# A change to a kernel

A Trainium2 kernel in raw Bass. Each change is traced through the code before it is run; then its result is given, and at the end why.

## The inputs

The reference program's inputs, by name, type and shape:

~~~text
L0_attn_hidden_states: float32 [2, 512, 512]
L0_attn_in_proj_w: float32 [18560, 512]
L0_attn_conv_w: float32 [10240, 1, 4]
L0_attn_conv_b: float32 [10240]
L0_attn_dt_bias: float32 [128]
L0_attn_D: float32 [128]
L0_attn_norm_w: float32 [8192]
L0_attn_out_proj_w: float32 [512, 8192]
L0_ffn_w1: float32 [1376, 512]
L0_ffn_w3: float32 [1376, 512]
L0_ffn_w2: float32 [512, 1376]
L0_ffn_lora_A1: float32 [16, 512]
L0_ffn_lora_B1: float32 [1376, 16]
L0_ffn_lora_A3: float32 [16, 512]
L0_ffn_lora_B3: float32 [1376, 16]
L0_ffn_lora_A2: float32 [16, 1376]
L0_ffn_lora_B2: float32 [512, 16]
~~~

## The kernel

This version passes the check below. Parts that the changes do not touch are left out, as marked.

~~~python
import concourse.bass as bass
from concourse import mybir
from contextlib import ExitStack
P = 128
BATCH, SEQ, DM = 2, 512, 512
CHUNK = 128
NC = SEQ // CHUNK
KT = DM // P
NH, HD, NS, NG = 128, 64, 128, 8
INTER = NH * HD
GH = NH // NG
GC = GH * HD
CT = GC // P
NBLK = CT + 2
BLK_B, BLK_C = CT, CT + 1
TAPS = 4
HALF = GC // 2
HH = GH // 2
HID, RANK = 1376, 16
OT = (HID + P - 1) // P
EPS = 1e-5
DT_MIN, DT_MAX = 0.001, 100.0
NU = BATCH * NG
LAST = NU + 1
UNIT_SLICES = NBLK + CT + CT
PAR = NBLK * 5 + CT + CT
PAR_NW, PAR_D = NBLK * 5, NBLK * 5 + CT
TILE_SLICES = 4
# ... lines 29 to 35 stand in the diff
    return u % BATCH
def group_of(u):
    return u // BATCH
def table(keys):
    return {key: n + 1 for n, key in enumerate(keys)}
def step_units(t):
    return (t if t < NU else None, t - 1 if 1 <= t <= NU else None, t - 2 if 2 <= t <= LAST else None)
def step_slices(t, c):
    u, _, w = step_units(t)
    xs = [("x", u, k) for k in X_AT[c]] if u is not None else []
    gs = [("gate", w, k) for k in G_AT[c]] if w is not None else []
    out = []
    if c < 2:
        for n in range(4):
            out += xs[n:n + 1] + gs[n:n + 1]
        if w is not None and w % BATCH == 0:
            os = [("out", group_of(w), 4 * c + n) for n in range(4)]
# ... lines 53 to 60 left out
def stream():
    every = []
    for t in range(LAST + 1):
# ... lines 64 to 74 stand in the diff
PLACE = {s: n for n, s in enumerate(STREAM)}
RING = [s for s in STREAM if s[0] in ("x", "gate", "A", "w1", "w3")]
SLOT = {s: n % SW for n, s in enumerate(RING)}
def build(nc, x_in, w_stream, dt_w, f_stream, params, head_rows, const_f, out):
# ... lines 79 to 81 left out
    with ctx:
        def sb(name, shape, dt=fp32):
            return ctx.enter_context(nc.sbuf_tensor(name, shape, dt))
        def sem(name):
            return ctx.enter_context(nc.semaphore(name))
        xT_h = sb("xT_h", [P, BATCH, KT, SEQ], f32r)
        xT_l = sb("xT_l", [P, BATCH, KT, SEQ], f32r)
        acc = sb("acc", [P, BATCH, NC, DM])
        wo_h = sb("wo_h", [P, CT, 512], f32r)
        wo_l = sb("wo_l", [P, CT, 512], f32r)
# ... lines 92 to 94 left out
        x_ch = sb("x_ch", [P, 3, CT, SEQ])
# ... lines 96 to 102 left out
        ebc = sb("ebc", [P, CT, CHUNK])
# ... lines 104 to 120 left out
        bank = [ctx.enter_context(nc.psum_tensor(f"bank{n}", [P, 512], fp32)) for n in range(8)]
        YD, YO = bank[3], bank[4]
        css = nc.dram_tensor("css", [BATCH, NC, NH, CHUNK], fp32).ap()
        ecs = nc.dram_tensor("ecs", [BATCH, NC, NH, CHUNK], fp32).ap()
        gsd = nc.dram_tensor("gsd", [BATCH, P, NG, 4 * NC * GH], fp32).ap()
        s_const, s_hrow = sem("s_const"), sem("s_hrow")
        s_xin = [sem(f"s_xin{b}") for b in range(BATCH)]
        s_scr = [sem(f"s_scr{b}") for b in range(BATCH)]
        s_xres = [sem(f"s_xres{b}") for b in range(BATCH)]
        s_raw = [sem(f"s_raw{n}") for n in range(RAW)]
        s_cs, s_gs, s_par = ([sem(f"s_{what}{n}") for n in range(2)] for what in ("cs", "gs", "par"))
        s_e, s_out = sem("s_e"), sem("s_out")
        s_hi, s_lo, s_olo = sem("s_hi"), sem("s_lo"), sem("s_olo")
        n_hi = table(STREAM)
        n_lo = table(s for s in STREAM if s[0] != "out")
        n_olo = table(s for s in STREAM if s[0] == "out")
        s_use = sem("s_use")
        n_use = table(RING)
        scan = [(u, c) for u in range(NU) for c in range(NC)]
        halves = table((u, c, h) for u, c in scan for h in range(2))
        early = table((u, c, h) for u, c in scan if c + 1 < NC for h in range(2))
        late = table((u, c, h) for u, c in scan if c > 0 for h in range(2))
        s_xtr, s_ymm, s_smm = sem("s_xtr"), sem("s_ymm"), sem("s_smm")
        s_gram, s_btr, s_oh, s_ssq = sem("s_gram"), sem("s_btr"), sem("s_oh"), sem("s_ssq")
        n_xtr = n_ymm = n_oh = n_xdt = n_pm = n_exp = n_y = n_yhi = n_ylo = n_sq = halves
# ... lines 146 to 152 stand in the diff
        gates = table((u, k) for u in range(NU) for k in range(CT))
        n_gsl = n_yg = gates
# ... lines 155 to 161 stand in the diff
        n_xdec = table((u, c) for u, c in scan if c + 1 < NC)
        NORMS = table(("in", 0, "in", 1, "attn", 0, "mid", 0, "attn", 1, "mid", 1, "fin", 0, "fin", 1)[n:n + 2] for n in range(0, 16, 2))
        s_bn, s_mv, s_lne, s_lnr, s_xn = sem("s_bn"), sem("s_mv"), sem("s_lne"), sem("s_lnr"), sem("s_xn")
        s_nrm, s_x1, s_fin = sem("s_nrm"), sem("s_x1"), sem("s_fin")
        TRANS = table((("in", 0), ("in", 1), ("mid", 0), ("mid", 1)))
# ... lines 167 to 173 left out
        n_tile = table((b, o) for b in range(BATCH) for o in range(OT))
        def xp_order():
            order = []
# ... lines 177 to 183 stand in the diff
                        order += [("ssq", w, c - 2), ("out", w, O_AT[c][1])]
            for b in range(BATCH):
                order.append(("A", b, 0))
                for o in range(OT):
                    order += [("w1", b, o), ("w3", b, o)]
                    if b == 0 and o == T_MID1:
                        order += [("T", 1, kt) for kt in range(KT)]
# ... lines 191 to 194 left out
        def m_order():
            order = []
            for t in range(1, LAST + 1):
                _, v, w = step_units(t)
                for c in range(NC):
# ... lines 200 to 202 left out
                    if c >= 2 and w is not None:
                        order.append(("out", w, O_AT[c][0]))
# ... lines 205 to 209 left out
        def xp_bank(what):
            return bank[XP_AT[what] % XPB]
        def m_bank(what):
            return bank[5 + M_AT[what] % MB]
# ... lines 214 to 243 left out
        def _(sp):
            cursor = [0]
            def load_slice():
                n = cursor[0]
                kind, a, k = what = STREAM[n]
                if n >= RAW:
# ... lines 250 to 252 left out
                    else:
                        sp.wait_ge(s_lo, n_lo[before])
# ... lines 255 to 273 left out
            def load_growth(u, c):
                b, g = batch_of(u), group_of(u)
# ... lines 276 to 280 left out
                for j in range(2):
                    sp.dma_start(ebc[j * HD:(j + 1) * HD, :, :], rows[j].unsqueeze(0).to_broadcast([HD, CT, CHUNK])).then_inc(s_e, 16)
            def load_sets(u):
# ... lines 284 to 286 left out
                sp.dma_start(gs[:, u % 2, :, :].rearrange("p r h -> p (r h)"), gsd[batch_of(u), :, group_of(u), :]).then_inc(s_gs[u % 2], 16)
            def load_params(g):
                if g >= 2:
                    sp.wait_ge(s_y, n_y[2 * (g - 2) + 1, NC - 1, 1])
                    sp.wait_ge(s_olo, n_olo["out", g - 2, CT - 1])
                sp.dma_start(cpar[:, g % 2, :], params[g]).then_inc(s_par[g % 2], 16)
# ... lines 293 to 304 left out
                sp.dma_start(hrow[:, n, :], head_rows[n:n + 1, :].to_broadcast([P, NH])).then_inc(s_hrow, 16)
            load_params(0)
# ... lines 307 to 313 stand in the diff
            load_sets(0)
            load_decays(0, 0)
            def beside(t, c):
# ... lines 317 to 324 left out
                if w is not None and w % BATCH == 1 and c == 2 and group_of(w) + 2 < NG:
                    load_params(group_of(w) + 2)
            def load_until(what):
                while cursor[0] <= PLACE[what]:
                    load_slice()
            steps = [(t, c) for t in range(LAST + 1) for c in range(NC)]
            for n, (t, c) in enumerate(steps):
                before = [s for s in step_slices(*steps[n - 1]) if s[0] != "out"] if n else []
                if before:
                    load_until(RING[min(RING.index(before[-1]) + SW, len(RING) - 1)])
# ... lines 335 to 340 left out
                if t >= NU and c == 1:
                    b = t - NU
                    w = NU - 3 + b
# ... lines 344 to 351 left out
            while cursor[0] < len(STREAM):
                load_slice()
                if cursor[0] == PLACE["w2", 1, 1]:
                    store(0)
            store(1)
            sp.wait_ge(s_out, 16 * BATCH * NC)
        @block.gpsimd
        def _(pool):
            pool.memset(half_neg[:], -0.5).then_inc(s_half, 1)
            cursor = [0]
            def low(what):
                kind, a, k = what
                n = PLACE[what]
                src = raw[:, n % RAW, :]
                pool.wait_ge(s_hi, n_hi[what])
                if kind in ("x", "gate", "A", "w1", "w3"):
                    d = SLOT[what]
                    pool.tensor_tensor(sw_l[:, d, :], src, sw_h[:, d, :].bitcast(fp32), ALU.subtract).then_inc(s_lo, 1)
                elif kind == "dt":
                    pool.tensor_tensor(wo_l[:, 0, :], src, wo_h[:, 0, :].bitcast(fp32), ALU.subtract).then_inc(s_lo, 1)
                elif kind == "w2":
                    d = k % 2
                    pool.tensor_tensor(wo_l[:, d, :], src, wo_h[:, d, :].bitcast(fp32), ALU.subtract).then_inc(s_lo, 1)
                elif kind == "aux":
                    d = AUX(k)
                    pool.wait_ge(s_lo, n_lo["w3", a, k])
                    if a == 0 and k == 0:
                        pool.wait_ge(s_rstd, n_rstd[NU - 1, 1])
                    up = wo_h[32:64, d, 0:AUX_A2]
                    pool.tensor_tensor(up, raw[32:64, n % RAW, 0:AUX_A2], up.bitcast(fp32), ALU.subtract).then_inc(s_aux, 1)
                    pool.wait_ge(s_aux, n_tile[a, k])
                    a2 = wo_h[:, d, AUX_A2 + 32:AUX_A2 + 64]
# ... lines 384 to 390 stand in the diff
                    if STREAM[cursor[0]][0] != "out":
                        low(STREAM[cursor[0]])
                    cursor[0] += 1
# ... lines 394 to 404 left out
            def rstd(w, s):
                pool.wait_ge(s_rs, n_rs[w, s])
                at = slice(2 * s, 2 * s + 2)
                if w:
                    pool.wait_ge(s_acc, n_acc[w - 1, O_AT[2 + s][1]])
                pool.tensor_tensor(rst[:, 1, at], rst[:, 0, at], half_neg[:, 0:2], ALU.pow).then_inc(s_rstd, 1)
            def norm_scale(what):
                n = NORMS[what]
                pool.wait_ge(s_mv, NC * n)
                if what == ("fin", 1):
                    pool.wait_ge(s_nrm, NC)
                elif n > 1:
                    pool.wait_ge(s_xn, n - 1)
                pool.tensor_scalar(lnr[:, 0, :], mv[:, :, 1], EPS, None, ALU.add).then_inc(s_lne, 1)
                pool.wait_ge(s_lne, n)
                pool.tensor_tensor(lnr[:, 1, :], lnr[:, 0, :], half_neg[:, 0:NC], ALU.pow).then_inc(s_lnr, 1)
            def ahead_of(what):
                n = RING.index(what) + SW
                return RING[min(n, RING.index(("w3", 0, 0)))]
            def step(t, c):
                u, v, w = step_units(t)
                ring = [s for s in step_slices(t, c) if s[0] != "out"]
                if c < 2:
                    for n, s in enumerate(ring):
                        advance(ahead_of(s))
                        if n == 1 and v is not None:
                            decayed(v, c)
                else:
                    a, z = O_AT[c]
                    if w is not None:
                        y_low(w, a, 0)
                        y_low(w, a, 1)
                    for n, s in enumerate(ring):
                        advance(ahead_of(s))
                        if n == 0 and v is not None and c + 1 < NC:
                            decayed(v, c)
                    if not ring and v is not None and c + 1 < NC:
                        decayed(v, c)
                    if w is not None:
                        y_low(w, z, 0)
# ... lines 445 to 458 stand in the diff
            step(LAST, 0)
            norm_scale(("attn", 0))
            step(LAST, 1)
            norm_scale(("mid", 0))
            step(LAST, 2)
            step(LAST, 3)
            for b in range(BATCH):
                advance(("A", b, 0))
                for o in range(OT):
                    if b and o == 1:
                        norm_scale(("fin", 0))
                    advance(("w2", b, o))
                    if b == 0 and o == 2:
                        norm_scale(("attn", 1))
                    if b == 0 and o == 4:
                        norm_scale(("mid", 1))
                advance(("B2", b, 0))
                pool.wait_ge(s_lo, n_lo["B2", b, 0])
            norm_scale(("fin", 1))
        @block.scalar
        def _(act):
            cursor = [0]
            def high(what):
                kind, a, k = what
                n = PLACE[what]
                src = raw[:, n % RAW, :]
                act.wait_ge(s_raw[n % RAW], 16 * (n // RAW + 1))
                if kind in ("x", "gate", "A", "w1", "w3"):
                    r = n_use[what] - 1
                    if r >= SW:
                        act.wait_ge(s_use, n_use[RING[r - SW]])
                    act.copy(sw_h[:, SLOT[what], :], src).then_inc(s_hi, 1)
                elif kind == "out":
                    if a and k == 0:
                        act.wait_ge(s_oh, n_oh[2 * a - 1, NC - 1, 1])
                    if a == 0 and k == 0:
                        act.wait_ge(s_dtm, BATCH)
# ... lines 496 to 498 left out
                else:
                    if a == 0 and k == 0:
                        act.wait_ge(s_oh, n_oh[NU - 1, NC - 1, 1])
# ... lines 502 to 505 left out
                    else:
# ... lines 507 to 509 left out
                        elif a:
                            act.wait_ge(f_down, n_tile[a - 1, OT - 1 if (OT - 1) % 2 == k % 2 else OT - 2])
                    act.copy(wo_h[:, d, :], src).then_inc(s_hi, 1)
            def advance(what):
                while cursor[0] <= PLACE[what]:
                    high(STREAM[cursor[0]])
                    cursor[0] += 1
            def ahead_of(what):
                n = RING.index(what) + SW
                return RING[min(n, RING.index(("w3", 0, 0)))]
# ... lines 520 to 527 stand in the diff
                        act.wait_ge(s_scr[0], 48)
                        act.wait_ge(s_scr[1], 48)
                if k == BLK_B and u:
                    act.wait_ge(s_gram, u)
                    act.wait_ge(s_btr, u)
                if k == BLK_C and u >= 2:
                    act.wait_ge(s_ymm, n_ymm[u - 2, NC - 1, 1])
                act.activation(conv_of(u, k), xp_bank(("x", u, k))[:], ACT.Identity, bias=cpar[:, d, 5 * k + 4:5 * k + 5],
                               scale=cpar[:, d, 5 * k + 3:5 * k + 4]).then_inc(s_tap0, 1)
            def conv_silu(u, k):
                act.wait_ge(s_tap, n_tap[u, k, TAPS - 2])
                act.activation(conv_of(u, k), conv_of(u, k), ACT.Silu).then_inc(s_csl, 1)
# ... lines 540 to 547 left out
            def clamped(u, c, n):
                d = pair(u, c) % 2
                if n == 0:
                    act.wait_ge(s_cs[d], 16 * (pair(u, c) // 2 + 1))
                    if c == 0:
                        act.wait_ge(s_gs[u % 2], 16 * (u // 2 + 1))
                for h in range(n * GH // 4, (n + 1) * GH // 4):
                    last = act.activation(pm[:, d, h, :], pm[:, d, h, :], ACT.Relu, bias=gs[:, u % 2, R_CS + c, h:h + 1], scale=-1.0)
                last.then_inc(s_rel, 1)
            def decays(u, c):
                d = pair(u, c) % 2
                for h in range(2):
                    part = pm[:, d, h * HH:(h + 1) * HH, :]
                    act.wait_ge(s_rel, 4 * pair(u, c) + 2 * h + 2)
                    act.activation(part, part, ACT.Exp, scale=-1.0).then_inc(s_exp, 1)
# ... lines 563 to 573 left out
            def squares(w, c, h):
                if c == 0:
                    act.wait_ge(s_yg, n_yg[w, CT - 1])
# ... lines 577 to 579 left out
            def step(t, c):
# ... lines 581 to 589 left out
                for n, s in enumerate(ring):
                    if s[0] == "x":
                        first_tap(u, s[2])
                        waiting.append(s[2])
# ... lines 594 to 605 left out
                    if len(waiting) > 1:
                        conv_silu(u, waiting.pop(0))
                    if n == 4 and follows is not None:
                        decays(*follows)
                if not ring:
# ... lines 611 to 616 left out
                    if follows is not None:
                        for q in range(4):
                            clamped(*follows, q)
# ... lines 620 to 622 left out
                for k in waiting:
                    conv_silu(u, k)
                if len(ring) <= 4 and follows is not None:
                    decays(*follows)
            def token_high(what, kt, src):
                b = what[1]
                n = KT * (TRANS[what] - 1) + kt + 1
                act.wait_ge(s_tr, n)
                act.copy(xT_h[:, b, kt, :], src[:]).then_inc(s_trh, 1)
            def softplus(b):
                act.wait_ge(s_dtc, N_DTC * b + 2)
                act.activation(scratch(b, 2), scratch(b, 1), ACT.Exp, scale=-1.0).then_inc(s_sp, 1)
                act.wait_ge(s_sp, 2 * b + 1)
                act.activation(scratch(b, 3), scratch(b, 2), ACT.Ln, bias=1.0).then_inc(s_sp, 1)
            def rows(b, r):
                return sets(b)[:, :, r:r + NC, :].rearrange("p g c h -> p c g h")
            def keep_dt(b):
                act.wait_ge(s_dtc, N_DTC * b + 4)
                act.copy(rows(b, R_DT), per_chunk(scratch(b, 0))).then_inc(s_dexp, 1)
            def keep_sums(b):
                act.wait_ge(s_dtc, N_DTC * b + 6)
                act.activation(scratch(b, 3), bank[5][:], ACT.Exp).then_inc(s_dexp, 1)
                for n, r in ((2, R_DEC), (3, R_CD)):
                    act.wait_ge(s_csm, 3 * b + n)
                    act.activation(rows(b, r), per_chunk(bank[4 + n][:]), ACT.Exp).then_inc(s_dexp, 1)
# ... lines 648 to 670 stand in the diff
            def low_high(b):
                act.wait_ge(s_use, n_use["A", b, 0])
# ... lines 673 to 681 stand in the diff
                n = n_tile[b, o]
                act.wait_ge(f_up, n)
                if n > 1:
                    act.wait_ge(f_g, n - 1)
                act.activation(sg[:, 0, :], xp_bank(("w1", b, o))[:], ACT.Silu).then_inc(f_silu, 1)
                act.wait_ge(f_g, n)
                if n > YB:
                    act.wait_ge(f_down, n - YB)
# ... lines 690 to 696 stand in the diff
                        advance(("w3", b, o + 1))
                    hidden(b, o)
                    if o + 1 < OT:
                        advance(("w2", b, o + 1))
                    if b == 0 and o == T_MID1:
# ... lines 702 to 707 stand in the diff
        def _(dve):
            cursor = [0]
            def taps(u, k):
                d, dst = group_of(u) % 2, conv_of(u, k)
                src = xp_bank(("x", u, k))
                for i in range(TAPS - 1):
                    sh = i + 1
                    if i == 0:
                        dve.wait_ge(s_tap0, n_tap0[u, k])
                    else:
                        dve.wait_ge(s_tap, n_tap[u, k, i - 1])
                    w = 5 * k + (TAPS - 1 - sh)
                    dve.scalar_tensor_tensor(dst[:, sh:], src[:, 0:SEQ - sh], cpar[:, d, w:w + 1], dst[:, sh:],
                                             op0=ALU.mult, op1=ALU.add).then_inc(s_tap, 1)
            def out_low(what):
                _, g, k = what
                n = PLACE[what]
# ... lines 725 to 727 left out
            def advance(what):
                while cursor[0] <= PLACE[what]:
                    if STREAM[cursor[0]][0] == "out":
                        out_low(STREAM[cursor[0]])
                    cursor[0] += 1
            def ahead_of(what):
                n = RING.index(what) + SW
                return RING[min(n, RING.index(("w3", 0, 0)))]
# ... lines 736 to 807 left out
            def add_out(w, c):
                b, g = batch_of(w), group_of(w)
                dve.wait_ge(s_oh, n_oh[w, c, 1])
                dve.wait_ge(s_rstd, n_rstd[w, c // 2])
                if g == 0 and c == 0:
                    dve.wait_ge(s_scr[b], 48)
                scale = rst[:, 1, c:c + 1]
                if g == 0:
                    dve.tensor_scalar(acc[:, b, c, :], out_bank(w, c)[:], scale, None, ALU.mult).then_inc(s_acc, 1)
                else:
                    dve.scalar_tensor_tensor(acc[:, b, c, :], out_bank(w, c)[:], scale, acc[:, b, c, :],
                                             op0=ALU.mult, op1=ALU.add).then_inc(s_acc, 1)
            def pending(t, c):
                if c in (0, 3):
                    w = t - 2 if c else t - 3
                    if 0 <= w < NU:
                        return w, O_AT[2][1] if c else O_AT[3][1]
                return None
# ... lines 826 to 832 stand in the diff
                        mask_base(v)
                    with_dt(v, c)
                    scores(v, c)
                if c < 2:
                    seen = 0
                    for n, s in enumerate(ring):
                        if s[0] == "x":
                            taps(u, s[2])
                        else:
                            gated(w, s[2])
                        advance(ahead_of(s))
# ... lines 844 to 850 left out
                else:
                    if len(ring) > 0:
                        taps(u, ring[0][2])
                    if w is not None:
                        reduced(w, O_AT[c][0])
                    if v is not None:
                        y_half(v, c, 0)
                    if len(ring) > 1:
                        taps(u, ring[1][2])
                    if w is not None:
                        reduced(w, O_AT[c][1])
# ... lines 862 to 883 left out
            def token_low(what, kt, src):
                b = what[1]
                n = KT * (TRANS[what] - 1) + kt + 1
                dve.wait_ge(s_trh, n)
                dve.tensor_tensor(xT_l[:, b, kt, :], src[:], xT_h[:, b, kt, :].bitcast(fp32), ALU.subtract).then_inc(s_trl, 1)
            def every(n):
# ... lines 890 to 892 left out
            def step_sizes(b):
                z, za = scratch(b, 0), scratch(b, 1)
                if b == 0:
                    dve.wait_ge(s_hrow, 32)
                dve.wait_ge(s_dtm, b + 1)
                dve.tensor_tensor(by_chunk(z), by_chunk(bank[4][:]), every(0), ALU.add).then_inc(s_dtc, 1)
                dve.wait_ge(s_dtc, N_DTC * b + 1)
                dve.scalar_tensor_tensor(za, z, -1.0, z, op0=ALU.mult, op1=ALU.max).then_inc(s_dtc, 1)
            def step_clip(b):
                z, dA = scratch(b, 0), scratch(b, 1)
                dve.wait_ge(s_sp, 2 * b + 2)
                dve.scalar_tensor_tensor(z, z, 0.0, scratch(b, 3), op0=ALU.max, op1=ALU.add).then_inc(s_dtc, 1)
                dve.wait_ge(s_dtc, N_DTC * b + 3)
                dve.tensor_scalar(z, z, DT_MIN, DT_MAX, ALU.max, ALU.min).then_inc(s_dtc, 1)
                dve.wait_ge(s_dtc, N_DTC * b + 4)
                dve.tensor_tensor(by_chunk(dA), by_chunk(z), every(1), ALU.mult).then_inc(s_dtc, 1)
            def keep_cumulative(b):
# ... lines 910 to 941 stand in the diff
            def attn_norm(b):
                stats(("attn", b), lambda j: acc[:, b, j, :])
# ... lines 944 to 955 left out
            def tail0(n):
                if n == 1:
                    dve.wait_ge(s_acc, n_acc[NU - 2, NC - 1])
# ... lines 959 to 961 left out
            def tail1(n):
                if n == 0:
                    mid_norm(0)
                if n == 2:
# ... lines 966 to 974 stand in the diff
                part = wo_h[64:96, LOW(b), :]
                dve.scalar_tensor_tensor(part, xp_bank(("A", b, 0))[64:96, :], 2.0, part.bitcast(fp32),
                                         op0=ALU.mult, op1=ALU.subtract).then_inc(f_lowl, 1)
# ... lines 978 to 987 left out
            def final(b):
                dve.wait_ge(f_end, b + 1)
                stats(("fin", b), lambda j: bank[3 + j][:])
                dve.wait_ge(s_lnr, NORMS["fin", b])
                for j in range(NC):
                    last = dve.tensor_scalar(x_ch[:, 1 + b, j, :], bank[3 + j][:], mv[:, j, 0:1], lnr[:, 1, j:j + 1], ALU.subtract, ALU.mult)
                    last.then_inc(s_nrm, 1)
# ... lines 995 to 1002 stand in the diff
                    hidden(b, o)
                    if b == 0 and o == 1:
                        dve.wait_ge(s_acc, n_acc[NU - 1, NC - 1])
# ... lines 1006 to 1009 left out
                    if b == 0 and o == 5:
                        mid_out(1)
# ... lines 1012 to 1017 stand in the diff
                                         op0=ALU.mult, op1=ALU.subtract).then_inc(f_s2l, 1)
                final(b)
        @block.tensor
        def _(pe):
            def xp_free(n):
# ... lines 1023 to 1025 left out
                if kind == "x":
                    pe.wait_ge(s_tap, n_tap[a, k, TAPS - 2])
                elif kind == "gate":
                    pe.wait_ge(s_gsl, n_gsl[a, k])
                elif kind == "T":
                    pe.wait_ge(s_trl, KT * (TRANS["mid", a] - 1) + k + 1)
                elif kind == "A":
# ... lines 1033 to 1061 left out
            def channels(what, b, last=True):
                xp_free(XP_AT[what])
                pe.wait_ge(s_lo, n_lo[what])
                d = SLOT[what]
                for kt in range(KT):
                    col = slice(kt * P, (kt + 1) * P)
                    mm = products3(xp_bank(what)[:], (sw_h[:, d, col], sw_l[:, d, col]), (xT_h[:, b, kt, :], xT_l[:, b, kt, :]),
                                   kt == 0, last and kt == KT - 1)
                return mm
            def project(u, k):
                channels(("x", u, k), batch_of(u)).then_inc(s_use, 1)
            def gate(w, k):
                channels(("gate", w, k), batch_of(w)).then_inc(s_use, 1)
            def gram(u):
                m_free(("gram", u))
                pe.wait_ge(s_csl, n_csl[u, BLK_C])
# ... lines 1078 to 1080 left out
            def turn_b(u):
                m_free(("btr", u))
                for c in range(NC):
                    mm = pe.transpose(m_bank(("btr", u))[:, tok(c)], b_ch[:, tok(c)], IDENT)
# ... lines 1085 to 1090 stand in the diff
            def y_half(u, c, h):
                if (u, c, h) != (0, 0, 0):
                    before = (u, c, 0) if h else (u, c - 1, 1) if c else (u - 1, NC - 1, 1)
# ... lines 1094 to 1124 left out
            def project_out(w, c):
# ... lines 1126 to 1129 left out
                for h in range(2):
                    d = (n_ylo[w, c, h] - 1) % YB
                    pe.wait_ge(s_ylo, n_ylo[w, c, h])
                    for n in range(4):
                        k = 4 * h + n
                        if c == 0 and w % BATCH == 0:
                            pe.wait_ge(s_olo, n_olo["out", group_of(w), k])
                        mm = products3(out_bank(w, c)[:], (yT_h[:, d, n, :], yT_l[:, d, n, :]), (wo_h[:, k, :], wo_l[:, k, :]),
                                       k == 0, k == CT - 1)
                    mm.then_inc(s_oh, 1)
            def step(t, c):
                u, v, w = step_units(t)
                ring = [s for s in step_slices(t, c) if s[0] != "out"]
                if v is not None:
# ... lines 1144 to 1151 stand in the diff
                    seen = 0
                    for s in ring:
                        if s[0] == "x":
                            project(u, s[2])
                        else:
                            gate(w, s[2])
                        seen += 1
                        if seen == 2 and v is not None:
                            y_half(v, c, 0)
                        if seen == min(4, len(ring)) and v is not None:
                            y_half(v, c, 1)
                            states(v, c)
                else:
                    for s in ring:
                        project(u, s[2])
                    if v is not None:
                        y_half(v, c, 0)
                    if w is not None:
                        project_out(w, O_AT[c][0])
                    if v is not None:
                        y_half(v, c, 1)
                        if c + 1 < NC:
                            states(v, c)
                    if w is not None:
                        sum_squares(w, c - 2)
                        project_out(w, O_AT[c][1])
            T_BANKS = [3, 5, 6, 7]
# ... lines 1179 to 1184 left out
            def step_products(b):
                pe.wait_ge(s_lo, n_lo["dt", 0, 0])
                if b:
                    pe.wait_ge(s_dtc, N_DTC * (b - 1) + 1)
                for j in range(NC):
                    for kt in range(KT):
                        col = slice(kt * P, (kt + 1) * P)
                        mm = products3(bank[4][:, tok(j)], (xT_h[:, b, kt, tok(j)], xT_l[:, b, kt, tok(j)]), (wo_h[:, 0, col], wo_l[:, 0, col]),
                                       kt == 0, kt == KT - 1)
                mm.then_inc(s_dtm, 1)
            def step_sums(b):
                pe.wait_ge(s_dtc, N_DTC * b + 5)
                pe.wait_ge(s_trl, KT * (b + 1))
                dA = scratch(b, 1)
                for j in range(NC):
                    mm = pe.matmul(bank[5][:, tok(j)], dA[:, tok(j)], TRI_LE, start=True, stop=True)
                mm.then_inc(s_csm, 1)
                pe.matmul(bank[6][:], TRI_GT, dA, start=True, stop=True).then_inc(s_csm, 1)
                pe.matmul(bank[7][:], ONES, dA, start=True, stop=True).then_inc(s_csm, 1)
            def step_turns(b):
                pe.wait_ge(s_dtc, N_DTC * b + 6)
                for j in range(NC):
                    mm = pe.transpose(bank[3][:, tok(j)], scratch(b, 2)[:, tok(j)], IDENT)
                mm.then_inc(s_ncm, 1)
            pe.wait_ge(s_const, 16)
# ... lines 1210 to 1249 stand in the diff
                    if n == 0:
                        pe.wait_ge(s_lo, n_lo["aux", b, o])
# ... lines 1252 to 1254 left out
            def down(b, o):
                n = n_tile[b, o]
                pe.wait_ge(f_lo, n)
                pe.wait_ge(s_lo, n_lo["w2", b, o])
                if o == 0:
# ... lines 1260 to 1262 left out
                    else:
                        pe.wait_ge(s_acc, n_acc[NU - 1, NC - 1])
                        pe.wait_ge(s_ye, n_ye[NU - 1, NC - 1, 1])
                d, y = o % 2, n % YB
                for j in range(NC):
                    products3(bank[3 + j][:], (yT_h[:, y, j, :], yT_l[:, y, j, :]), (wo_h[:, d, :], wo_l[:, d, :]), o == 0, False)
# ... lines 1269 to 1276 stand in the diff
                        down(b, o - 1)
                    if b == 0 and o == T_MID1:
# ... lines 1279 to 1284 stand in the diff
                for j in range(NC):
                    mm = pe.matmul(bank[3 + j][:], wo_h[:, S2, tok(j)], wo_h[:, B2S, :], start=False, stop=True)
                mm.then_inc(f_end, 1)
def kernel(L0_attn_hidden_states, L0_attn_in_proj_w, L0_attn_conv_w, L0_attn_conv_b, L0_attn_dt_bias, L0_attn_D,
# ... lines 1289 to 1297 left out
    def rows_of(first, count):
        return w_in[first:first + count].reshape(count, KT, P).transpose(2, 1, 0)
    def channels(g, k):
        if k < CT:
            return g * GC + k * P
        return INTER + (k - CT) * NG * NS + g * NS
    w_out = np.asarray(L0_attn_out_proj_w)
    stream_ = np.empty((NG * UNIT_SLICES, P, 512), f32)
    for g in range(NG):
        at = g * UNIT_SLICES
        for k in range(NBLK):
            stream_[at + k] = rows_of(INTER + channels(g, k), P).reshape(P, 512)
        for k in range(CT):
            c0 = g * GC + k * P
            stream_[at + NBLK + k] = rows_of(c0, P).reshape(P, 512)
            stream_[at + NBLK + CT + k] = w_out[:, c0:c0 + P].T
    dt_w = rows_of(INTER + conv_dim, NH).reshape(P, 512)
    conv_w = np.asarray(L0_attn_conv_w).reshape(conv_dim, TAPS)
# ... lines 1316 to 1331 left out
    w2, a2 = np.asarray(L0_ffn_w2), np.asarray(L0_ffn_lora_A2)
# ... lines 1333 to 1340 left out
        at = 1 + TILE_SLICES * o
# ... lines 1342 to 1363 left out
~~~

## The check

Each version is built for the chip and then run in the instruction-level simulator with its race detector on. The run must end, and the outputs must be finite and agree with the reference within bounds. A version can fail by a data race, a semaphore race, a deadlock, NaN or inf, wrong values, a read of memory that it has not written, or a refusal by the build. The simulator fills memory that was never written with NaN and refuses most reads of bytes that still belong to an earlier tile.

## Change 1, to the kernel above

~~~diff
--- before.py
+++ after.py
@@ -29,7 +29,8 @@
 FFN_SLICES = 1 + TILE_SLICES * OT + 1
 AUX_B1, AUX_B3, AUX_A2 = 0, P, 2 * P
 RAW, SW, XPB, MB, YB = 4, 4, 3, 3, 3
-X_AT = [[0, 1, 2], [3, 4, 5], [6, 7], [BLK_B, BLK_C]]
+X_AT = [[BLK_B, BLK_C, 0], [1, 2, 3], [4, 5], [6, 7]]
+X_ORDER = [k for ks in X_AT for k in ks]
 G_AT = [[0, 1, 2, 3], [4, 5, 6, 7], [], []]
 O_AT = [[], [], [0, 1], [2, 3]]
 def batch_of(u):
@@ -64,11 +65,14 @@
         for c in range(NC):
             every += step_slices(t, c)
             if t == 0 and c == 0:
-                every.insert(2, ("dt", 0, 0))
+                every.insert(0, ("dt", 0, 0))
     for b in range(BATCH):
-        every.append(("A", b, 0))
+        if b == 0:
+            every.append(("A", b, 0))
         for o in range(OT):
             every += [("w1", b, o), ("w3", b, o), ("aux", b, o), ("w2", b, o)]
+        if b + 1 < BATCH:
+            every.append(("A", b + 1, 0))
         every.append(("B2", b, 0))
     return every
 STREAM = stream()
@@ -146,7 +150,7 @@
         n_smm = n_st = early
         n_ye = late
         n_ssq = n_rs = n_rstd = table((u, s) for u in range(NU) for s in range(2))
-        blocks = table((u, k) for u in range(NU) for k in range(NBLK))
+        blocks = table((u, k) for u in range(NU) for k in X_ORDER)
         s_tap0, s_csl = sem("s_tap0"), sem("s_csl")
         n_tap0 = n_csl = blocks
         s_gsl, s_rel, s_exp, s_btk, s_yhi, s_sq = sem("s_gsl"), sem("s_rel"), sem("s_exp"), sem("s_btk"), sem("s_yhi"), sem("s_sq")
@@ -155,7 +159,7 @@
         s_tap, s_xdt, s_pm, s_cb, s_ye = sem("s_tap"), sem("s_xdt"), sem("s_pm"), sem("s_cb"), sem("s_ye")
         s_y, s_yg, s_st, s_std = sem("s_y"), sem("s_yg"), sem("s_st"), sem("s_std")
         s_red, s_rs, s_acc = sem("s_red"), sem("s_rs"), sem("s_acc")
-        n_tap = table((u, k, i) for u in range(NU) for k in range(NBLK) for i in range(TAPS - 1))
+        n_tap = table((u, k, i) for u in range(NU) for k in X_ORDER for i in range(TAPS - 1))
         n_std = table((u, c) for u, c in scan if 0 < c < NC - 1)
         n_acc = n_red = table(scan)
         s_xdec, s_rstd, s_ylo, s_half = sem("s_xdec"), sem("s_rstd"), sem("s_ylo"), sem("s_half")
@@ -177,7 +181,7 @@
             for t in range(LAST + 1):
                 w = step_units(t)[2]
                 for c in range(NC):
-                    if (t, c) == (LAST, 2):
+                    if (t, c) == (LAST, 3):
                         order += [("T", 0, kt) for kt in range(KT)]
                     order += [s for s in step_slices(t, c) if s[0] != "out"]
                     if c >= 2 and w is not None:
@@ -307,7 +311,7 @@
             for j in range(NC):
                 sp.dma_start(acc[:, 1, j, :], x_in[1, j * P:(j + 1) * P, :]).then_inc(s_xin[1], 16)
             load_params(1)
-            while cursor[0] <= PLACE["x", 0, NBLK - 1]:
+            while cursor[0] <= PLACE["x", 0, X_ORDER[-1]]:
                 load_slice()
             store_sets(0)
             sp.wait_ge(s_scr[0], 48)
@@ -384,7 +388,7 @@
                     pool.tensor_tensor(a2, raw[:, n % RAW, AUX_A2 + 32:AUX_A2 + 64], a2.bitcast(fp32), ALU.subtract).then_inc(s_lo, 1)
                 else:
                     row = wo_h[96:128, B2S, :]
-                    pool.wait_ge(s_lo, n_lo["w2", a, OT - 1])
+                    pool.wait_ge(s_lo, n_lo["w2", a, OT - 1] if a + 1 == BATCH else n_lo["A", a + 1, 0])
                     pool.tensor_tensor(row, raw[96:128, n % RAW, :], row.bitcast(fp32), ALU.subtract).then_inc(s_lo, 1)
             def advance(what):
                 while cursor[0] <= PLACE[what]:
@@ -445,14 +449,11 @@
                         y_low(w, z, 1)
                         rstd(w, c - 2)
             pool.wait_ge(s_half, 1)
-            for s in RING[:2]:
-                advance(s)
             norm_scale(("in", 0))
             advance(RING[SW - 1])
+            norm_scale(("in", 1))
             for c in range(NC):
                 step(0, c)
-                if c == 1:
-                    norm_scale(("in", 1))
             for t in range(1, LAST):
                 for c in range(NC):
                     step(t, c)
@@ -520,8 +521,9 @@
             def first_tap(u, k):
                 d = group_of(u) % 2
                 act.wait_ge(s_use, n_use["x", u, k])
+                if k == X_ORDER[0]:
+                    act.wait_ge(s_par[d], 16 * (group_of(u) // 2 + 1))
                 if k == 0:
-                    act.wait_ge(s_par[d], 16 * (group_of(u) // 2 + 1))
                     if u >= 3:
                         act.wait_ge(s_ylo, n_ylo[u - 3, NC - 1, 1])
                     if u == 2:
@@ -648,23 +650,46 @@
                 act.wait_ge(s_ncm, b + 1)
                 act.copy(rows(b, R_CS), per_chunk(bank[3][:])).then_inc(s_dexp, 1)
             T_BANKS = [3, 5, 6, 7]
-            advance(RING[1])
+            def tap_first(k):
+                first_tap(0, k)
+                advance(ahead_of(("x", 0, k)))
+            advance(RING[0])
             for kt in range(KT):
                 token_high(("in", 0), kt, bank[T_BANKS[kt]])
             advance(RING[SW - 1])
-            for c in range(NC):
-                if c == 1:
-                    softplus(0)
-                    keep_dt(0)
-                if c == 2:
-                    keep_sums(0)
-                    for kt in range(KT):
-                        token_high(("in", 1), kt, bank[T_BANKS[kt]])
-                if c == 3:
-                    softplus(1)
-                    keep_dt(1)
-                    keep_sums(1)
-                step(0, c)
+            softplus(0)
+            tap_first(BLK_B)
+            keep_dt(0)
+            tap_first(BLK_C)
+            conv_silu(0, BLK_B)
+            tap_first(0)
+            keep_sums(0)
+            tap_first(1)
+            conv_silu(0, BLK_C)
+            conv_silu(0, 0)
+            for kt in range(KT):
+                token_high(("in", 1), kt, bank[T_BANKS[kt]])
+            tap_first(2)
+            conv_silu(0, 1)
+            tap_first(3)
+            conv_silu(0, 2)
+            tap_first(4)
+            softplus(1)
+            keep_dt(1)
+            clamped(0, 0, 0)
+            tap_first(5)
+            clamped(0, 0, 1)
+            tap_first(6)
+            clamped(0, 0, 2)
+            keep_sums(1)
+            clamped(0, 0, 3)
+            decays(0, 0)
+            conv_silu(0, 3)
+            conv_silu(0, 4)
+            tap_first(7)
+            conv_silu(0, 5)
+            conv_silu(0, 6)
+            conv_silu(0, 7)
             for t in range(1, LAST):
                 for c in range(NC):
                     step(t, c)
@@ -673,9 +698,9 @@
                 act.activation(wo_h[:, LOW(b), :], xp_bank(("A", b, 0))[:], ACT.Copy, scale=2.0).then_inc(f_lowh, 1)
             step(LAST, 0)
             step(LAST, 1)
+            step(LAST, 2)
             for kt in range(KT):
                 token_high(("mid", 0), kt, xp_bank(("T", 0, kt)))
-            step(LAST, 2)
             step(LAST, 3)
             advance(("A", 0, 0))
             def hidden(b, o):
@@ -690,7 +715,8 @@
                 act.copy(yT_h[:, n % YB, :, :].rearrange("p a n -> p (a n)"), sg[:, 1, :]).then_inc(f_hi, 1)
             for b in range(BATCH):
                 advance(("w3", b, 0))
-                low_high(b)
+                if b == 0:
+                    low_high(b)
                 advance(("w2", b, 0))
                 for o in range(OT):
                     if o + 1 < OT:
@@ -702,6 +728,8 @@
                         for kt in range(KT):
                             token_high(("mid", 1), kt, xp_bank(("T", 1, kt)))
                 advance(("B2", b, 0))
+                if b + 1 < BATCH:
+                    low_high(b + 1)
                 act.wait_ge(f_down, OT * (b + 1))
                 act.activation(wo_h[:, S2, :], bank[7][:], ACT.Copy, scale=2.0).then_inc(f_s2h, 1)
         @block.vector
@@ -826,7 +854,7 @@
             def step(t, c, extra=lambda n: None):
                 u, v, w = step_units(t)
                 ring = [s for s in step_slices(t, c) if s[0] != "out"]
-                if pending(t, c):
+                if pending(t, c) and (t, c) != (LAST, 3):
                     add_out(*pending(t, c))
                 if v is not None:
                     if c == 0:
@@ -910,32 +938,35 @@
                 dve.wait_ge(s_csm, 3 * b + 1)
                 dve.tensor_copy(scratch(b, 2), bank[5][:]).then_inc(s_dtc, 1)
             T_BANKS = [3, 5, 6, 7]
-            def input_norm(b):
+            def input_stats(b):
                 dve.wait_ge(s_xin[b], 16 * NC)
                 stats(("in", b), lambda j: acc[:, b, j, :])
+            def input_norm(b):
                 normalise(("in", b), lambda j: scratch(b, j), lambda j: acc[:, b, j, :])
+            input_stats(0)
             input_norm(0)
             for kt in range(KT):
                 token_low(("in", 0), kt, bank[T_BANKS[kt]])
+            step_sizes(0)
+            input_stats(1)
+            step_clip(0)
+            taps(0, BLK_B)
+            keep_cumulative(0)
+            taps(0, BLK_C)
+            input_norm(1)
             taps(0, 0)
             taps(0, 1)
-            step_sizes(0)
-            taps(0, 2)
-            step_clip(0)
-            taps(0, 3)
-            input_norm(1)
-            taps(0, 4)
-            keep_cumulative(0)
-            taps(0, 5)
             for kt in range(KT):
                 token_low(("in", 1), kt, bank[T_BANKS[kt]])
+            taps(0, 2)
+            step_sizes(1)
+            taps(0, 3)
+            taps(0, 4)
+            step_clip(1)
+            taps(0, 5)
+            keep_cumulative(1)
             taps(0, 6)
-            step_sizes(1)
             taps(0, 7)
-            step_clip(1)
-            keep_cumulative(1)
-            taps(0, 8)
-            taps(0, 9)
             for t in range(1, LAST):
                 for c in range(NC):
                     step(t, c)
@@ -966,9 +997,10 @@
                     mid_out(0)
             step(LAST, 0, tail0)
             step(LAST, 1, tail1)
+            step(LAST, 2)
+            add_out(NU - 1, O_AT[2][1])
             for kt in range(KT):
                 token_low(("mid", 0), kt, xp_bank(("T", 0, kt)))
-            step(LAST, 2)
             step(LAST, 3)
             def low_low(b):
                 dve.wait_ge(f_lowh, b + 1)
@@ -995,8 +1027,8 @@
                 for j in range(NC):
                     dve.wait_ge(s_nrm, NC * b + j + 1)
                     dve.tensor_tensor(acc[:, b, j, :], x_ch[:, 1 + b, j, :], acc[:, b, j, :], ALU.add).then_inc(s_fin, 1)
+            low_low(0)
             for b in range(BATCH):
-                low_low(b)
                 for o in range(OT):
                     if b == 0 and o == 0:
                         add_out(NU - 1, NC - 1)
@@ -1012,6 +1044,8 @@
                     if b == 0 and o == T_MID1:
                         for kt in range(KT):
                             token_low(("mid", 1), kt, xp_bank(("T", 1, kt)))
+                if b + 1 < BATCH:
+                    low_low(b + 1)
                 dve.wait_ge(f_s2h, b + 1)
                 part = wo_h[64:96, S2, :]
                 dve.scalar_tensor_tensor(part, bank[7][64:96, :], 2.0, part.bitcast(fp32),
@@ -1085,6 +1119,8 @@
                 mm.then_inc(s_btr, 1)
             def turn_x(u, c, h):
                 m_free(("xt", u, c, h))
+                if c == 0:
+                    pe.wait_ge(s_csl, n_csl[u, 4 * h + 3])
                 for n in range(4):
                     mm = pe.transpose(m_bank(("xt", u, c, h))[:, tok(n)], x_ch[:, u % 3, 4 * h + n, tok(c)], IDENT)
                 mm.then_inc(s_xtr, 1)
@@ -1144,8 +1180,6 @@
                     if c == 0:
                         gram(v)
                         turn_b(v)
-                    if c == 0:
-                        pe.wait_ge(s_csl, n_csl[v, CT - 1])
                     turn_x(v, c, 0)
                     turn_x(v, c, 1)
                 if c < 2:
@@ -1210,40 +1244,40 @@
             for kt in range(KT):
                 turn_tokens(("in", 0), kt, bank[T_BANKS[kt]], lambda j: scratch(0, j))
             pe.wait_ge(s_trl, KT)
+            step_products(0)
+            project(0, BLK_B)
+            project(0, BLK_C)
             project(0, 0)
+            step_sums(0)
             project(0, 1)
-            step_products(0)
+            step_turns(0)
             project(0, 2)
-            project(0, 3)
-            project(0, 4)
-            step_sums(0)
-            project(0, 5)
-            step_turns(0)
-            project(0, 6)
             pe.wait_ge(s_dexp, N_DEXP)
             for kt in range(KT):
                 turn_tokens(("in", 1), kt, bank[T_BANKS[kt]], lambda j: scratch(1, j))
-            project(0, 7)
+            project(0, 3)
             pe.wait_ge(s_trl, 2 * KT)
             step_products(1)
-            project(0, 8)
+            project(0, 4)
+            project(0, 5)
             step_sums(1)
+            project(0, 6)
             step_turns(1)
-            project(0, 9)
+            project(0, 7)
             pe.wait_ge(s_dexp, 2 * N_DEXP)
             for t in range(1, LAST):
                 for c in range(NC):
                     step(t, c)
             step(LAST, 0)
             step(LAST, 1)
+            step(LAST, 2)
             for kt in range(KT):
                 xp_free(XP_AT["T", 0, kt])
                 turn_tokens(("mid", 0), kt, xp_bank(("T", 0, kt)), xn_of(0))
+            step(LAST, 3)
             def lora_low(b):
                 pe.wait_ge(s_trl, KT * TRANS["mid", b])
                 channels(("A", b, 0), b).then_inc(s_use, 1)
-            step(LAST, 2)
-            step(LAST, 3)
             def up(b, o):
                 for n, kind in enumerate(("w1", "w3")):
                     channels((kind, b, o), b, last=False).then_inc(s_use, 1)
@@ -1269,8 +1303,8 @@
                 a2 = wo_h[:, AUX(o), AUX_A2:AUX_A2 + P]
                 pe.matmul(bank[7][:], a2, yT_h[:, y, :, :].rearrange("p a n -> p (a n)"), start=o == 0, stop=False)
                 pe.matmul(bank[7][:], a2, yT_l[:, y, :, :].rearrange("p a n -> p (a n)"), start=False, stop=o == OT - 1).then_inc(f_down, 1)
+            lora_low(0)
             for b in range(BATCH):
-                lora_low(b)
                 for o in range(OT):
                     up(b, o)
                     if o:
@@ -1279,6 +1313,8 @@
                         for kt in range(KT):
                             xp_free(XP_AT["T", 1, kt])
                             turn_tokens(("mid", 1), kt, xp_bank(("T", 1, kt)), xn_of(1))
+                if b + 1 < BATCH:
+                    lora_low(b + 1)
                 down(b, OT - 1)
                 pe.wait_ge(f_s2l, b + 1)
                 pe.wait_ge(s_lo, n_lo["B2", b, 0])
~~~

### Trace

1. Hunks in order.
- X_AT becomes [[8,9,0],[1,2,3],[4,5],[6,7]] (CT=8, BLK_B=8, BLK_C=9), and X_ORDER is new.
- The `dt` slice moves to stream place 0. ("A",1,0) moves before ("B2",0,0).
- `blocks` (s_tap0, s_csl) and n_tap follow X_ORDER.
- T(0) in the XP order moves from before (LAST,2) to before (LAST,3).
- SP loads until x(0,7). Pool's B2 wait changes, and norm_scale("in",1) moves up.
- The s_par wait moves to block 8.
- The ACT, DVE and PE prologues are rewritten: banks 3 to 7, XP banks 0 to 2, s_dtc, s_csm, s_ncm, s_dexp.
- In the tail, mid-0 tokens go after step(LAST,2), and `add_out(NU-1, 1)` moves with them.
- The A(1) low path moves before the end of batch 0.
- The csl wait moves into turn_x.

2. Do the counters match program order? ACT calls first_tap on 8,9,0,1,2,3,4,5,6,7 and conv_silu on 8,9,0,1,...,7. DVE taps follow 8,9,0,1,...,7. PE projects in the same order. All match X_ORDER, so n_tap0, n_csl, n_tap and n_use name the right events.

3. Startup ring. Stream places are dt 0, x8 1, x9 2, x0 3, x1 4, x2 5, ..., x7 10, then x(1,8) 11. ACT `advance(RING[0])` makes dt and x8 high, then `advance(RING[SW-1])` runs to x1. Place 4 reuses raw slot 0, which needs the low of dt. Pool makes that right after norm_scale("in",0), which needs only DVE's stats. Pool reaches x1 before `norm_scale(("in", 1))`, so step_products(0) and projects 8, 9, 0, 1 have their lows.

4. Can norm_scale("in",1) stall Pool? It waits for s_mv 8 and s_xn 1. DVE reaches input_stats(1) after step_sizes(0), which needs s_dtm 1 and thus the dt low that Pool has already issued. The acc[1] load is issued before SP's slice loop. DVE consumed lnr for in0 before s_xn 1, and Pool had read mv before the s_lnr on which DVE's first normalise waits. Closed.

5. PSUM banks in the prologue.
- step_sums(0) writes 5, 6, 7 after `pe.wait_ge(s_trl, KT * (b + 1))`, so the in-0 token reads are over.
- step_turns(0) writes bank 3 after s_dtc 6, which also follows DVE's copy of bank 5.
- The in-1 turns write 3, 5, 6, 7 after `s_dexp, N_DEXP`, which ACT's last bank-3 copy completes.
- step_products(1) rewrites bank 4 after s_dtc 1.
- step_sums(1) follows s_trl 8 and s_dtc 11.

6. Cycle test for the prologue. ACT keep_sums(0) needs step_turns(0), behind project(0,1). That project reuses XP bank 0 and needs taps(0,8), which DVE runs before keep_cumulative(0). PE project(0,2) needs taps 9 and the low of x2; Pool makes it after norm_scale("in",1), which needs neither. DVE taps(0,1) precede token_low in-1, and ACT first-taps 1 before token_high in-1. No ring.

7. ACT runs further ahead of keep_sums(1): tap_first(4) needs the high of RING[10] (place 11), and tap_first(6) needs RING[12] (place 13). SP loads RING[11] at (0,3) and RING[13] at (1,0). If SP waited for set 1 before place 13, this would hang. The call that stores set 1 is in lines left out, so this stays unsettled. Otherwise place 13 needs only the low of place 9 (x6), and x6 is projected before ACT asks.

8. clamped(0,0,0) before keep_sums(1): it waits s_cs[0] 16 and s_gs[0] 16. SP issues load_sets(0) and load_decays(0,0) after s_scr[0] 48, which depends on set 0 alone. s_rel reaches 4, as `decays(0,0)` asks (2, then 4).

9. Steady state. Does writing b_ch at step (t,0) overtake its readers? `if k == BLK_B and u:` waits s_gram u and s_btr u. PE issues gram(v) and turn_b(v) before project(u,8). The c_ch wait n_ymm[u-2,3,1] is met in step t-1. gram waits csl of block 9, now position 2, which covers b_ch and c_ch but no x block. The new turn_x wait is n_csl[u,3] for half 0 and n_csl[u,7] for half 1. Each covers exactly the four blocks read, and later PE work inherits the last.

10. First x_ch write: the waits for ylo[u-3] and, at u=2, s_scr sit at k==0. Block 0 is still the first of blocks 0..7, so x_ch slots stay guarded. The parameter wait sits on block 8, the first reader of cpar.

11. Tail XP order: ssq(15,0), out(15,1), T0..T3, ssq(15,1), out(15,3). PE emits step(LAST,2), four turns, step(LAST,3), which matches. T2 reuses the bank of out(15,1). DVE now runs add_out(15,1) before token_low, and step(LAST,3) skips it by `(t, c) != (LAST, 3)`. Left in its old place it would have blocked; moved, n_acc still goes 15.0, 15.1, 15.2, 15.3. rstd(15,0) comes from Pool's step(LAST,2), independent of the tokens. T3 reuses T0's bank, released by that token's low.

12. A(1): XP order keeps A(1) after w3(0,10), and PE calls lora_low(1) after up(0,10). Its low is made in Pool's `advance(("B2", b, 0))`, its high in ACT's same advance, needing s_use of w3(0,9) at most. low_high(1) waits s_use of A(1), which follows up(0,10), so batch 0's LOW readers are complete. Matmuls complete in program order by the Trainium skill's TensorE page. ACT reaches the f_down wait only after low_high(1), and PE's down(0,10) does not wait for that. DVE low_low(1) precedes its f_s2h wait in the same order.

13. Pool's B2(0) wait on n_lo["A",1,0] is now the immediately preceding low; for batch 1 it remains w2(1,10). Both are met. load_slice's address arithmetic for A and B2 is left out.

14. Weighing: every printed counter, bank and buffer order closes. The riskiest new access is the early b_ch write, closed by `act.wait_ge(s_gram, u)` and s_btr. The open point is the unseen place of the set-1 store, where a failure would be a hang. The forecast is a pass.

Verdict before the run: it passes the check (chance of passing: 77 in 100).

### Result

The version passed the check. It also gave the right result on a Trainium2 chip.

## Why change 1 passed

A near version failed with a data race:

~~~text
RaceCondition: Serialization hazard (Pool instruction with Q7 core 6 reading SBUF partitions 96-111 then Pool instruction with Q7 core 0 reading SBUF partitions 96-111): the earlier instruction is Pool instruction #572 and engine Pool is only synchronized with Pool instructions through #571 when the current instruction issues; two Q7 cores both reading, or both writing, the same 16 SBUF partitions at the same time can corrupt data and hang the Pool engine (seen on trn2 hardware). Make the Pool engine wait for the earlier instruction's completion before it issues the current one.
Earlier instruction:
[cut]
~~~

From that version to this one:

~~~diff
--- before.py
+++ after.py
@@ -389,5 +389,5 @@
                 else:
                     row = wo_h[96:128, B2S, :]
-                    pool.wait_ge(s_lo, n_lo["w2", a, OT - 1])
+                    pool.wait_ge(s_lo, n_lo["w2", a, OT - 1] if a + 1 == BATCH else n_lo["A", a + 1, 0])
                     pool.tensor_tensor(row, raw[96:128, n % RAW, :], row.bitcast(fp32), ALU.subtract).then_inc(s_lo, 1)
             def advance(what):
~~~

The place most easily broken is Pool's low half of `("B2", 0, 0)`. Its operand `raw[96:128, ...]` starts at partition 96. By the settled core map, Q7 core 0 therefore reads partitions 96-111. The low of `("A", 1, 0)` spans all partitions, so core 6 reads 96-111 there.

Change 1 puts `("A", b + 1, 0)` directly before `("B2", b, 0)` in `stream()`. Pool therefore issues the A low between the low of w2(0,10) and that of B2. The near version still waited for `n_lo["w2", a, OT - 1]`, one count short. Its message fits: Pool is synchronized only through #571, and the earlier instruction is #572, core 6 against core 0. The message does not name the pair, but the repair alters only B2(0)'s wait, and only by the count of the A(1) low, so the pair is A(1) and B2(0).

The passing line waits for `n_lo["A", a + 1, 0]` when `a + 1 < BATCH`. For the last batch no A slice intervenes, so w2(1,10) is still the preceding low. In the kernel before the change the w2 wait sufficed for both batches, since both A slices stood before their tiles.

The Trainium skill's GPSIMD page supports it in part: consecutive Pool instructions are no barrier between Q7 cores.

The trace in hindsight. The forecast was right. Step 13 touched the deciding line: A(1) is "the immediately preceding low". It only found the waits "met" and never said why the wait is needed, and step 14 ranked the b_ch write as riskiest.

Step 12's "needing s_use of w3(0,9) at most" holds as a bound but is loose: four ring places before A(1) is w1(0,9), which is used one place earlier. Step 9 is false at "covers exactly the four blocks read": `n_csl[u,3]` is position 6 and `n_csl[u,7]` position 10, so the waits cover six and ten blocks. That does not change the outcome.

Step 7's doubt over the set-1 store, in left-out lines, is settled as no hang. Step 11's full s_acc order also rests partly on left-out lines.

To carry over. When a slice is moved in a stream that Pool processes, check that each Pool instruction whose operands start at another partition still waits for the completion of the Pool instruction now directly before it, where two Q7 cores would touch the same 16 partitions.
